# A change to a kernel

A Trainium2 kernel in raw Bass. Each change is traced through the code before it is run; then its result is given, and at the end why.

## The inputs

From the reference program:

~~~python
kernel_name = 'mk_gnn_ffn_d1_gnn_r8_d18d3a'
~~~

The reference program's inputs, by name, type and shape:

~~~text
x: float32 [12500, 256]
src: int32 [200000]
dst: int32 [200000]
edge_weight: float32 [200000]
L0_gnn_c1_w1: float32 [256, 256]
L0_gnn_c1_b1: float32 [256]
L0_gnn_c1_w2: float32 [256, 256]
L0_gnn_c1_b2: float32 [256]
L0_gnn_c1_g: float32 [256]
L0_gnn_c1_b: float32 [256]
L0_gnn_bn1_g: float32 [256]
L0_gnn_bn1_b: float32 [256]
L0_gnn_c2_w1: float32 [256, 256]
L0_gnn_c2_b1: float32 [256]
L0_gnn_c2_w2: float32 [256, 256]
L0_gnn_c2_b2: float32 [256]
L0_gnn_c2_g: float32 [256]
L0_gnn_c2_b: float32 [256]
L0_gnn_bn2_g: float32 [256]
L0_gnn_bn2_b: float32 [256]
L0_ffn_gamma: float32 [256]
L0_ffn_beta: float32 [256]
L0_ffn_Wr: float32 [256, 8]
L0_ffn_br: float32 [8]
L0_ffn_W1: float32 [8, 256, 512]
L0_ffn_b1: float32 [8, 512]
L0_ffn_W2: float32 [8, 512, 256]
L0_ffn_b2: float32 [8, 256]
~~~

## The kernel

This version passes the check below. Parts that the changes do not touch are left out, as marked.

~~~python
from contextlib import ExitStack, contextmanager
import concourse.bass as bass
from concourse import mybir
ALU = mybir.AluOpType
ACT = mybir.ActivationFunctionType
F32 = mybir.dt.float32
F32R = mybir.dt.float32r
BF16 = mybir.dt.bfloat16
I32 = mybir.dt.int32
U32 = mybir.dt.uint32
P = 128
EPS = 1e-5
NODES = 12500
C = 256
CG = C // P
NODE_TILES = -(-NODES // P)
NODES_PAD = NODE_TILES * P
EDGES = 200000
EDGE_TILES = -(-EDGES // P)
STEPS = EDGE_TILES + NODE_TILES - 1
STEP_CHUNKS = -(-STEPS // P)
EDGE_ROWS = STEP_CHUNKS * P
RING = 16
# ... lines 24 to 45 stand in the diff
GROUP = 7
GROUPS = NODE_TILES // GROUP
assert GROUPS * GROUP == NODE_TILES and GROUPS % 2 == 0
EXPERTS = 8
HIDDEN = 512
HG = HIDDEN // P
# ... lines 52 to 55 left out
TABLE_ROWS = TABLE_TILES * P
OUT_ROWS = NODES_PAD + P
def gate(eng, sem, value, passed):
    eng.wait_ge(sem, value)
    eng.sem_inc(passed, 1)
@contextmanager
def phase(nc, name):
    held = []
    def semaphore(n):
        held.append(nc.alloc_semaphore(name=f"{name}_{n}"))
        return held[-1]
    with ExitStack() as ctx:
        yield (lambda n, shape, dt: ctx.enter_context(nc.sbuf_tensor(f"{name}_{n}", shape, dt)),
               lambda n, shape, dt: ctx.enter_context(nc.psum_tensor(f"{name}_{n}", shape, dt)),
               semaphore, ctx)
    nc.clear_and_free_semaphores(held)
    nc.all_engine_barrier()
def plan_tiles(nc, d, t):
    with phase(nc, "pt") as (sb, ps, sem, ctx):
# ... lines 75 to 80 stand in the diff
        f_src = sb("f_src", [P, K, P], F32)
        f_dst = sb("f_dst", [P, K, P], F32)
        wide_tiles = ps("wide_tiles", [P, 512], F32)
        turned = ps("turned", [P, 4, 512], F32)
        s_iota = sem("iota")
        s_chain = sem("chain")
        s_exceeding = sem("exceeding")
        s_wide = sem("wide")
        s_list = sem("list")
        s_row = sem("row")
        s_rows = [sem(f"rows{a}") for a in range(3)]
        s_float = [sem(f"float{a}") for a in range(2)]
        s_turned = sem("turned")
# ... lines 94 to 98 left out
        s_columns = sem("columns")
        groups = [(a, c, min(c + 4, K)) for a in range(3) for c in range(0, K, 4)]
        block = ctx.enter_context(nc.Block())
        @block.sync
        def _(sp):
# ... lines 104 to 112 left out
            sp.dma_start(t["step_nodes"][0:1, :], d["step_list"].rearrange("(a n) -> a n", a=1)).then_inc(s_row, 16)
# ... lines 114 to 118 left out
            sp.wait_ge(s_row, 16)
# ... lines 120 to 122 left out
        def _(pool):
            pool.memset(t["ident"][:], 0.0).then_inc(s_ident, 1)
# ... lines 125 to 130 stand in the diff
            pool.iota(t["iota_i"][:], [[1, P]], base=0, channel_multiplier=0).then_inc(s_iota, 1)
            pool.memset(t["zeros"][:], 0.0).then_inc(s_pad, 1)
# ... lines 133 to 135 left out
            pool.affine_select(out=t["before"][:], in_=t["ones"][:], compare_op=ALU.is_gt, fill=0.0, base=0,
                               pattern=[[1, P]], channel_multiplier=-1).then_inc(s_pad, 1)
        @block.vector
        def _(dve):
            n = [0]
            def link(ins):
                n[0] += 1
                ins.then_inc(s_chain, 1)
                dve.wait_ge(s_chain, n[0])
            dve.memset(t["edge_dst"][:, EDGE_ROWS:], 0.0)
            dve.memset(t["edge_w"][:, EDGE_ROWS:], 0.0)
            dve.wait_ge(s_rows[0], 16)
            dve.tensor_copy(f_src[:], g_src[:]).then_inc(s_float[0], 1)
# ... lines 149 to 157 stand in the diff
            dve.wait_ge(s_wide, 1)
            dve.tensor_scalar(t["wide"][:], wide_tiles[0:1, 0:1], 0.5, None, ALU.is_gt).then_inc(s_mask, 1)
            for g, (a, c0, c1) in enumerate(groups):
                dve.wait_ge(s_turned, g + 1)
                dest = (t["edge_src"], t["edge_dst"], t["edge_w"])[a]
                dve.tensor_copy(dest[:, c0 * P:c1 * P], turned[:, g % 4, 0:(c1 - c0) * P]).then_inc(s_out, 1)
        @block.tensor
        def _(pe):
            pe.wait_ge(s_pad, 2)
            pe.wait_ge(s_exceeding, 1)
            pe.matmul(wide_tiles[:, 0:1], t["ones"][:], exceeding[:], start=True, stop=True).then_inc(s_wide, 1)
# ... lines 169 to 182 left out
def plan_steps(nc, d, t):
    with phase(nc, "pl") as (sb, ps, sem, ctx):
        K = STEP_CHUNKS
# ... lines 186 to 200 left out
        g_dst = sb("g_dst", [P, K, P], I32)
# ... lines 202 to 205 left out
        turned = ps("turned", [P, 4, 512], F32)
        s_in = sem("in")
        s_iota = sem("iota")
# ... lines 209 to 212 left out
        s_node = sem("node")
        s_list = sem("list")
        s_row = sem("row")
        s_rows = [sem(f"rows{a}") for a in range(3)]
        s_float = [sem(f"float{a}") for a in range(2)]
        s_turned = sem("turned")
        s_out = sem("out")
        groups = [(a, c, min(c + 4, K)) for a in range(3) for c in range(0, K, 4)]
        block = ctx.enter_context(nc.Block())
        @block.sync
        def _(sp):
            with nc.allow_non_contiguous_dma(reason="one word of each row, 1664 in all"):
                sp.dma_start(last_dst[:], d["dst"].rearrange("(c p) e -> p c e", p=P)[:, :, P - 1]).then_inc(s_in, 16)
            sp.wait_ge(s_node, 1)
            with nc.allow_non_contiguous_dma(reason="1664 words"):
                sp.dma_start(d["step_list"].rearrange("(c p) -> p c", p=P), step_node_i[:]).then_inc(s_list, 16)
            sp.wait_ge(s_list, 16)
        @block.scalar
        def _(act):
            act.wait_ge(s_list, 16)
            act.dma_start(t["step_nodes"][0:1, :], d["step_list"].rearrange("(a n) -> a n", a=1)).then_inc(s_row, 16)
            act.wait_ge(s_row, 16)
        @block.gpsimd
        def _(pool):
            pool.iota(tile_no_i[:], [[P, K]], base=1, channel_multiplier=1).then_inc(s_iota, 1)
            pool.iota(step_row_i[:], [[1, K * P]], base=0, channel_multiplier=0).then_inc(s_iota, 1)
            pool.wait_ge(s_tile, 2)
            for c in range(K):
                for a, (rows, dest) in enumerate(((d["src"], g_src), (d["dst"], g_dst), (d["ew"], g_ew))):
                    pool.indirect_dma_start(dest[:, c, :], None, rows,
                                            bass.IndirectOffsetOnAxis(ap=step_tile_i[:, c:c + 1], axis=0)
                                            ).then_inc(s_rows[a], 16)
# ... lines 245 to 247 left out
            def link(ins):
                n[0] += 1
                ins.then_inc(s_chain, 1)
                dve.wait_ge(s_chain, n[0])
# ... lines 252 to 281 left out
        def _(pe):
# ... lines 283 to 287 left out
            last.then_inc(s_count, 1)
            for g, (a, c0, c1) in enumerate(groups):
# ... lines 290 to 296 left out
                    pe.wait_ge(s_out, g - 3)
                rows = (f_src, f_dst, g_ew)[a]
# ... lines 299 to 304 stand in the diff
        x = sb("x", [P, 2, G, C], F32)
        stats = sb("stats", [P, G, 6], F32)
        moments = sb("moments", [P, G, 2], F32)
# ... lines 308 to 314 left out
        turned = ps("turned", [P, 3, 512], F32)
        product = ps("product", [P, 4, 512], F32)
        s_w = sem("s_w")
# ... lines 318 to 326 left out
        s_product = sem("s_product")
        s_biased = sem("s_biased")
# ... lines 329 to 334 stand in the diff
        block = ctx.enter_context(nc.Block())
        @block.sync
        def _(sp):
            sp.dma_start(w1[:], d["c1_w1"].rearrange("(k p) c -> p k c", p=P)).then_inc(s_w, 16)
            sp.dma_start(b1[:], d["c1_b1"].partition_broadcast(P)).then_inc(s_w, 16)
            sp.sem_inc(s_xn, 2 * G)
            with sp.Fori(0, GROUPS // 2) as i:
# ... lines 342 to 348 stand in the diff
            dve.sem_inc(s_biased, 4)
            def normalize(i, g, u):
                gate(dve, s_x[u], i * 16 + 16, passed)
                for j in range(G):
                    dve.bn_stats(stats[:, j, :], x[:, u, j, :]).then_inc(s_stat, 1)
                for j in range(G):
                    gate(dve, s_stat, g * G + j + 1, passed)
                    dve.bn_aggr(moments[:, j, :], stats[:, j, :]).then_inc(s_aggr, 1)
                gate(dve, s_aggr, (g + 1) * G, passed)
                dve.tensor_scalar(moments[:, :, 1], moments[:, :, 1], EPS, None, ALU.add).then_inc(s_var, 1)
            def scale(i, g, u):
# ... lines 360 to 391 left out
                pool.memset(t["sums"][:, :, tile * P:(tile + tiles) * P], 0.0)
# ... lines 393 to 463 left out
def sum_messages(nc, d, t, source, name, first_step, rounds):
    with phase(nc, name) as (sb, ps, sem, ctx):
        messages = sb("messages", [P, RING, C], F32)
        indices = sb("indices", [P, 2, HALF], I32)
        onehot = sb("onehot", [P, LEAD, P], F32)
        partial = ps("partial", [P, SUM_BANKS, 512], F32)
        s_message = [sem(f"s_message{k}") for k in range(RING)]
        s_index = sem("s_index")
        s_onehot = sem("s_onehot")
        s_multiplied = sem("s_multiplied")
        s_added = sem("s_added")
        passed = sem("passed")
        sums = t["sums"]
        block = ctx.enter_context(nc.Block())
        @block.sync
        def _(sp):
            sp.wait_ge(s_added, SUM_BANKS + rounds * RING)
        @block.scalar
        def _(act):
            with act.Fori(0, rounds) as i:
                for half in range(2):
                    first = i * RING + half * HALF
                    gate(act, s_multiplied, first + HALF, passed)
                    act.activation(indices[:, half, :], t["edge_src"][:, bass.ds(first_step + first, HALF)],
                                   ACT.Copy).then_inc(s_index, 1)
        @block.gpsimd
        def _(pool):
            with pool.Fori(0, rounds) as i:
                for k in range(RING):
                    if k % HALF == 0:
                        gate(pool, s_index, i * 2 + k // HALF + 1, passed)
                    pool.indirect_dma_start(messages[:, k, :], None, source,
                                            bass.IndirectOffsetOnAxis(ap=indices[:, k // HALF, k % HALF:k % HALF + 1],
                                                                      axis=0)).then_inc(s_message[k], 16)
# ... lines 498 to 512 left out
        def _(dve):
            def build(slot, step):
                return dve.tensor_scalar(onehot[:, slot, :], t["iota"][:], t["edge_dst"][:, bass.ds(first_step + step, 1)],
                                         t["edge_w"][:, bass.ds(first_step + step, 1)], ALU.is_equal, ALU.mult)
# ... lines 517 to 519 left out
            regs = [dve.alloc_register(f"{name}_node{k}") for k in range(4)]
            with dve.Fori(0, rounds) as i:
                for k in range(RING):
                    n = i * RING + k
                    if k % 4 == 0:
                        dve.load(regs, t["step_nodes"][0:1, bass.ds(first_step + n, 4)])
                        nodes = [dve.snap(r, min_val=0, max_val=NODES_PAD - 1) for r in regs]
                    where = sums[:, :, bass.ds(nodes[k % 4], P)]
                    dve.wait_ge(s_multiplied, RING + n + 1)
                    dve.wait_ge(s_added, SUM_BANKS + n)
                    dve.tensor_tensor(where, where, partial[:, k % SUM_BANKS, 0:C].rearrange("p (g n) -> p g n", g=CG),
                                      ALU.add).then_inc(s_added, 1)
# ... lines 532 to 679 stand in the diff
        s_chain = sem("s_chain")
# ... lines 681 to 749 stand in the diff
        def _(pool):
            for n in range(2):
                pool.wait_ge(s_var, n + 1)
                for co in range(CG):
                    pool.tensor_tensor(moments[:, co, 1:2], moments[:, co, 1:2], t["minus_half"][:],
                                       ALU.pow).then_inc(s_rstd, 1)
        @block.vector
        def _(dve):
            n = [0]
            def link(ins):
# ... lines 760 to 792 stand in the diff
        TILES = 4
        a = sb("a", [P, U, CG, COLS], F32)
        biased = sb("biased", [P, U, TILES, C], F32)
        h = sb("h", [P, U, TILES, C], F32)
        w1 = sb("w1", [P, CG, C], F32)
# ... lines 798 to 803 stand in the diff
        s_h = sem("s_h")
        s_stored = [sem(f"s_stored{u}") for u in range(U)]
        passed = sem("passed")
        h_view = d["h2"].rearrange("(n p) c -> p n c", p=P)
        LAST = NODE_TILES - CHUNKS * TILES
        block = ctx.enter_context(nc.Block())
        def over_chunks(eng, body):
            with eng.Fori(0, CHUNKS // U) as i:
                for u in range(U):
                    body(i, i * U + u, u, TILES)
            body(CHUNKS // U, CHUNKS, 0, LAST)
        @block.sync
        def _(sp):
            sp.dma_start(w1[:], d["c2_w1"].rearrange("(k p) c -> p k c", p=P)).then_inc(s_w, 16)
            sp.dma_start(b1[:], d["c2_b1"].partition_broadcast(P)).then_inc(s_w, 16)
            for u in range(U):
                sp.sem_inc(s_stored[u], 16)
            def store(i, chunk, u, tiles):
# ... lines 822 to 828 stand in the diff
        @block.scalar
        def _(act):
            act.preload_act_table(ACT.Relu)
            def norm(i, chunk, u, tiles):
                gate(act, s_product, (chunk + 1) * TILES, passed)
                for k in range(CG):
                    act.activation(a[:, u, k, 0:tiles * P], t["sums"][:, k, bass.ds(chunk * COLS, tiles * P)],
                                   ACT.Relu, bias=t["bn_shift"][:, k:k + 1],
                                   scale=t["bn_scale"][:, k:k + 1]).then_inc(s_a, 1)
# ... lines 838 to 865 left out
                dve.tensor_scalar(t["sums"][:, :, bass.ds(chunk * COLS, tiles * P)],
                                  t["zeros"][:, 0:1].unsqueeze(1).to_broadcast([P, CG, tiles * P]), 0.0, None, ALU.add)
            over_chunks(dve, bias)
        @block.gpsimd
        def _(pool):
            def relu(i, chunk, u, tiles):
                for j in range(tiles):
                    gate(pool, s_biased, TILES + chunk * TILES + j + 1, passed)
                    if j == 0:
                        gate(pool, s_stored[u], i * 16 + 16, passed)
                    pool.tensor_scalar(h[:, u, j, :], biased[:, u, j, :], 0.0, None, ALU.max).then_inc(s_h, 1)
            over_chunks(pool, relu)
def route_tokens(nc, d, t):
    with phase(nc, "rt") as (sb, ps, sem, ctx):
        G, E, N = GROUP, EXPERTS, GROUPS
# ... lines 881 to 886 left out
        turned = sb("turned", [P, 2, C], F32)
        node_down = sb("node_down", [P, NODE_TILES], F32)
        stats = sb("stats", [P, G, 6], F32)
        moments = sb("moments", [P, 2, G, 2], F32)
# ... lines 891 to 897 stand in the diff
        logits = sb("logits", [P, G, E], F32)
        top = sb("top", [P, G, E], F32)
        which = sb("which", [P, G, E], U32)
        which_f = sb("which_f", [P, G, E], F32)
        experts_i = sb("experts_i", [P, G, E], I32)
# ... lines 903 to 905 left out
        both = sb("both", [P, G, E], F32)
# ... lines 907 to 921 left out
        s_w = sem("s_w")
# ... lines 923 to 942 left out
        s_column = sem("s_column")
# ... lines 944 to 954 left out
        block = ctx.enter_context(nc.Block())
        @block.sync
        def _(sp):
            def load(g):
                if g >= 2:
                    sp.wait_ge(s_x1, g - 1)
                sp.dma_start(x[:, g % 2, :, :], x_view[:, g * G:(g + 1) * G, :]).then_inc(s_x[g % 2], 16)
# ... lines 962 to 1113 left out
            def link(ins):
                n[0] += 1
                ins.then_inc(s_chain, 1)
                dve.wait_ge(s_chain, n[0])
# ... lines 1118 to 1234 left out
def list_tiles(nc, d, t):
    with phase(nc, "lt") as (sb, ps, sem, ctx):
        E, L = EXPERTS, FFN_LIST
# ... lines 1238 to 1241 left out
        base = sb("base", [P, E], F32)
# ... lines 1243 to 1247 left out
        first = sb("first", [P, L], F32)
        after = sb("after", [P, L], F32)
        after_i = sb("after_i", [P, 2, L], I32)
        s_counts = sem("s_counts")
        s_iota = sem("s_iota")
        s_chain = sem("s_chain")
        block = ctx.enter_context(nc.Block())
# ... lines 1255 to 1265 left out
        def _(pe):
            pe.matmul(counts_ps[:, 0:E], t["ones"][:], t["chosen_by"][:], start=True, stop=True).then_inc(s_counts, 1)
        @block.gpsimd
        def _(pool):
            pool.iota(tile_i[:], [[1, L]], base=0, channel_multiplier=0).then_inc(s_iota, 1)
# ... lines 1271 to 1273 left out
            def link(ins):
                n[0] += 1
                ins.then_inc(s_chain, 1)
                dve.wait_ge(s_chain, n[0])
# ... lines 1278 to 1307 left out
ROWS_HELD = 6
# ... lines 1309 to 1313 left out
def run_experts(nc, d, t):
    with phase(nc, "ffn") as (sb, ps, sem, ctx):
        E = EXPERTS
        w1, w2, b1, b2 = (t[f"ffn_{n}"] for n in ("w1", "w2", "b1", "b2"))
        w1_high = sb("w1_high", [P, E * CG * HIDDEN], F32R)
        w2_high = sb("w2_high", [P, E * HG * C], F32R)
        w1_low, w2_low = w1[:].bitcast(F32R), w2[:].bitcast(F32R)
        table = sb("table", [P, TABLES, 2], I32)
        rows = sb("rows", [P, ROWS_HELD, C], F32)
# ... lines 1323 to 1337 left out
        s_high = sem("s_high")
# ... lines 1339 to 1356 left out
        passed = sem("passed")
        block = ctx.enter_context(nc.Block())
# ... lines 1359 to 1363 left out
            def load(tile, k):
                first = sp.value_load(t["tile_slot"][0:1, bass.ds(tile, 1)], min_val=0, max_val=TABLE_ROWS - P)
                sp.dma_start(table[:, k, :], d["table"][bass.ds(first, P), :]).then_inc(s_table[k], 16)
# ... lines 1367 to 1508 left out
        def _(dve):
# ... lines 1510 to 1541 left out
            with dve.Fori(0, FFN_ROUNDS) as i:
                for k in range(F):
# ... lines 1544 to 1552 left out
                    split_hidden(s + 1, 1 - q)
                    dve.wait_ge(s_two, 2 + s + 1)
# ... lines 1555 to 1560 stand in the diff
        t = {
            "ident": sb("ident", [P, P], F32),
            "ones": sb("ones", [P, P], F32),
            "before": sb("before", [P, P], F32),
# ... lines 1565 to 1567 left out
            "iota": sb("iota", [P, P], F32),
            "bn_scale": sb("bn_scale", [P, CG], F32),
            "bn_shift": sb("bn_shift", [P, CG], F32),
            "gamma": sb("gamma", [P, CG], F32),
            "beta": sb("beta", [P, CG], F32),
            "chosen_by": sb("chosen_by", [P, EXPERTS], F32),
            "wide": sb("wide", [1, 1], I32),
# ... lines 1575 to 1580 stand in the diff
        with ExitStack() as edges:
            for name, dt in (("edge_src", I32), ("edge_dst", F32), ("edge_w", F32)):
                t[name] = edges.enter_context(nc.sbuf_tensor(name, [P, STEP_ROOM], dt))
            t["step_nodes"] = edges.enter_context(nc.sbuf_tensor("step_nodes", [1, EDGE_ROWS], I32))
            with nc.sbuf_tensor("pad_slots", [P, TABLE_ROWS // P, 2], I32) as pad:
                t["pad_slots"] = pad
                plan_tiles(nc, d, t)
            wide = nc.values_load(t["wide"][0:1, 0:1], min_val=0, max_val=1)
            with nc.If(wide > 0):
# ... lines 1590 to 1603 stand in the diff
                           ("b2", EXPERTS * C)):
# ... lines 1605 to 1647 left out
~~~

## The check

Each version is built for the chip and then run in the instruction-level simulator with its race detector on. The run must end, and the outputs must be finite and agree with the reference within bounds. A version can fail by a data race, a semaphore race, a deadlock, NaN or inf, wrong values, a read of memory that it has not written, or a refusal by the build. The simulator fills memory that was never written with NaN and refuses most reads of bytes that still belong to an earlier tile.

## Change 1, to the kernel above

~~~diff
--- before.py
+++ after.py
@@ -24,22 +24,25 @@
 HALF = RING // 2
 SUM_BANKS = 4
 LEAD = 4
-ROUNDS = -(-EDGE_TILES // RING)
-MORE_ROUNDS = EDGE_ROWS // RING - ROUNDS
 assert EDGE_ROWS % RING == 0 and EDGE_ROWS >= STEPS and RING % SUM_BANKS == 0 and RING % LEAD == 0
-STEP_ROOM = EDGE_ROWS + LEAD
-TURN = 87
-BY_ROW = (70, 86)
-TURN_RING = 17
-TURN_BANKS = 3
-TURN_CHECK = 5
+STEP_ROOM = EDGE_ROWS + 2 * LEAD
+TURN = 32
+FETCHED = TURN - 1
+HALVES = ((0, 16), (16, FETCHED))
+TURN_BANKS = 4
+TURN_ONEHOTS = 8
 TURNS = -(-EDGE_TILES // TURN)
-ROW_SEMS = 4
+SHARE = P // 2
 ROW_BATCH = 16
-assert TURNS % 2 == 0 and TURN % TURN_BANKS == 0 and (TURN - len(BY_ROW)) % TURN_RING == 0
-MORE_FIRST = TURNS * TURN
-MORE_SUMS = -(-(STEPS - MORE_FIRST) // RING)
-assert MORE_FIRST + MORE_SUMS * RING <= EDGE_ROWS
+assert TURN % TURN_BANKS == 0 and TURN % TURN_ONEHOTS == 0 and SHARE % ROW_BATCH == 0
+ALL_ROUNDS = EDGE_ROWS // RING
+Z_COLS = 256
+Z_CHUNKS = TURNS
+Z_REST = NODES - (Z_CHUNKS - 1) * Z_COLS
+Z_AT = 16
+Z_PRODUCT = Z_AT + TURN_BANKS
+Z_STATS = Z_PRODUCT + 8
+assert 0 < Z_REST <= Z_COLS and Z_STATS < TURN
 COLS = 512
 CHUNKS = NODES // COLS
 REST = NODES - CHUNKS * COLS
@@ -75,6 +78,10 @@
         K = STEP_CHUNKS
         exceeds = sb("exceeds", [P, K], F32)
         exceeding = sb("exceeding", [P, 1], F32)
+        due_i = sb("due_i", [P, K], I32)
+        due = sb("due", [P, K], F32)
+        first_dst = sb("first_dst", [P, K], F32)
+        late = sb("late", [P, K], F32)
         g_src = sb("g_src", [P, K, P], I32)
         g_dst = sb("g_dst", [P, K, P], I32)
         g_ew = sb("g_ew", [P, K, P], F32)
@@ -125,6 +132,8 @@
             pool.wait_ge(s_ident, 1)
             pool.affine_select(out=t["ident"][:], in_=t["ident"][:], compare_op=ALU.not_equal, fill=1.0, base=0,
                                pattern=[[-1, P]], channel_multiplier=1).then_inc(s_ident, 1)
+            pool.iota(due_i[:], [[P * Z_COLS // TURN, K]], base=-Z_AT * Z_COLS // TURN,
+                      channel_multiplier=Z_COLS // TURN).then_inc(s_iota, 1)
             pool.iota(t["pad_slots"][:, :, 0], [[1, TABLE_ROWS // P]], base=0,
                       channel_multiplier=TABLE_ROWS // P).then_inc(s_iota, 1)
             pool.memset(t["pad_slots"][:, :, 1], 0).then_inc(s_iota, 1)
@@ -149,9 +158,13 @@
             dve.wait_ge(s_rows[1], 16)
             link(dve.tensor_tensor(f_dst[:], g_dst[:], g_dst[:, :, 0:1].to_broadcast([P, K, P]), ALU.subtract))
             dve.tensor_scalar(exceeds[:], f_dst[:, :, P - 1], float(P), None, ALU.is_ge).then_inc(s_float[1], 1)
+            link(dve.tensor_copy(first_dst[:], g_dst[:, :, 0]))
+            dve.wait_ge(s_iota, 4)
+            link(dve.tensor_scalar(due[:], due_i[:], float((Z_CHUNKS - 1) * Z_COLS), None, ALU.min))
+            link(dve.tensor_tensor(late[:], first_dst[:], due[:], ALU.is_lt))
             dve.wait_ge(s_float[1], 1)
-            dve.tensor_reduce(exceeding[:], exceeds[:], mybir.AxisListType.X, ALU.add).then_inc(s_exceeding, 1)
-            dve.wait_ge(s_iota, 3)
+            link(dve.tensor_tensor(late[:], late[:], exceeds[:], ALU.add))
+            dve.tensor_reduce(exceeding[:], late[:], mybir.AxisListType.X, ALU.add).then_inc(s_exceeding, 1)
             dve.tensor_copy(t["iota"][:], t["iota_i"][:]).then_inc(s_mask, 1)
             dve.tensor_scalar(t["pad_slots"][:, :, 0], t["pad_slots"][:, :, 0], P - 1, NODES_PAD,
                               ALU.bitwise_and, ALU.bitwise_or).then_inc(s_mask, 1)
@@ -299,6 +312,14 @@
                 for c in range(c0, c1):
                     last = pe.transpose(turned[:, g % 4, (c - c0) * P:(c - c0 + 1) * P], rows[:, c, :], t["ident"][:])
                 last.then_inc(s_turned, 1)
+LAYER_LOADS = 6
+def load_layer(nc, sp, d, t, layer, loaded):
+    sp.dma_start(t["w2"][:], d[layer + "_w2"].rearrange("(k p) c -> p k c", p=P)).then_inc(loaded, 16)
+    columns = (layer + "_b2", layer + "_g", layer + "_b", BATCH_NORM[layer] + "_g", BATCH_NORM[layer] + "_b")
+    with nc.allow_non_contiguous_dma(reason="256 words, one for each channel"):
+        for n, name in enumerate(columns):
+            sp.dma_start(t["columns"][:, n, :], d[name].rearrange("(k p) -> p k", p=P)).then_inc(loaded, 16)
+BATCH_NORM = {"c1": "bn1", "c2": "bn2"}
 def project_input(nc, d, t):
     with phase(nc, "pi") as (sb, ps, sem, ctx):
         G = GROUP
@@ -329,6 +350,7 @@
         s_h = sem("s_h")
         s_stored = [sem("s_stored0"), sem("s_stored1")]
         s_half = sem("s_half")
+        s_layer = sem("s_layer")
         passed = sem("passed")
         x_view = d["x"].rearrange("(n p) c -> p n c", p=P)
         h_view = d["h"].rearrange("(n p) c -> p n c", p=P)
@@ -342,7 +364,9 @@
                 for u in range(2):
                     sp.wait_ge(s_xn, (i * 2 + u + 1) * G)
                     sp.dma_start(x[:, u, :, :], x_view[:, bass.ds((i * 2 + u) * G, G), :]).then_inc(s_x[u], 16)
+            load_layer(nc, sp, d, t, "c1", s_layer)
             sp.wait_ge(s_w, 32)
+            sp.wait_ge(s_layer, 16 * LAYER_LOADS)
         @block.vector
         def _(dve):
             dve.wait_ge(s_w, 32)
@@ -532,148 +556,202 @@
                     build(k % LEAD, n + LEAD).then_inc(s_onehot, 1)
 def sum_by_turns(nc, d, t, source, name):
     with phase(nc, name) as (sb, ps, sem, ctx):
-        gathered = [p for p in range(TURN) if p not in BY_ROW]
-        ring_of = {p: n % TURN_RING for n, p in enumerate(gathered)}
-        use_of = {p: n // TURN_RING for n, p in enumerate(gathered)}
-        USES = len(gathered) // TURN_RING
-        messages = sb("messages", [P, TURN_RING, C], F32)
-        by_row = sb("by_row", [P, len(BY_ROW), C], F32)
-        row_index = sb("row_index", [1, len(BY_ROW), P], I32)
-        indices = sb("indices", [P, 2, TURN], I32)
-        onehot = sb("onehot", [P, TURN_BANKS, P], F32)
+        messages = sb("messages", [P, TURN, C], F32)
+        row_index = sb("row_index", [1, 2, SHARE], I32)
+        indices = sb("indices", [P, TURN], I32)
+        onehot = sb("onehot", [P, TURN_ONEHOTS, P], F32)
         partial = ps("partial", [P, TURN_BANKS, 512], F32)
-        s_message = [sem(f"s_message{k}") for k in range(TURN_RING)]
-        s_row = [[sem(f"s_row{b}_{n}") for n in range(ROW_SEMS)] for b in range(len(BY_ROW))]
-        s_column = [sem(f"s_column{b}") for b in range(len(BY_ROW))]
+        z = ps("z", [P, CG, Z_COLS], F32)
+        s_message = [sem(f"s_message{k}") for k in range(FETCHED)]
+        s_row = [sem("s_row_sp"), sem("s_row_act")]
+        s_column = [sem("s_column_sp"), sem("s_column_act")]
         s_index = sem("s_index")
         s_onehot = sem("s_onehot")
         s_multiplied = sem("s_multiplied")
         s_added = sem("s_added")
+        s_z = sem("s_z")
+        s_z_stats = sem("s_z_stats")
+        s_z_biased = sem("s_z_biased")
         passed = sem("passed")
         sums = t["sums"]
         block = ctx.enter_context(nc.Block())
+        def fetch_column(eng, b, turn):
+            with nc.allow_non_contiguous_dma(reason="one word of each partition"):
+                eng.dma_start(row_index[0:1, b, :],
+                              t["edge_src"][b * SHARE:(b + 1) * SHARE, bass.ds(turn * TURN + FETCHED, 1)]
+                              ).then_inc(s_column[b], 16)
         def fetch_rows(eng, regs, b, turn):
-            step = turn * TURN + BY_ROW[b]
-            with nc.allow_non_contiguous_dma(reason="one word of each partition"):
-                eng.dma_start(row_index[0:1, b, :], t["edge_src"][:, bass.ds(step, 1)]).then_inc(s_column[b], 16)
-            gate(eng, s_column[b], (turn + 1) * 16, passed)
-            for first in range(0, P, ROW_BATCH):
+            gate(eng, s_column[b], turn * 16 + 16, passed)
+            for first in range(0, SHARE, ROW_BATCH):
                 eng.load(regs, row_index[0:1, b, first:first + ROW_BATCH])
                 for n in range(ROW_BATCH):
                     node = eng.snap(regs[n], min_val=0, max_val=NODES_PAD - 1)
-                    eng.dma_start(by_row[first + n:first + n + 1, b, :], source[bass.ds(node, 1), :]
-                                  ).then_inc(s_row[b][n % ROW_SEMS], 16)
-        def row_registers(eng):
-            return [eng.alloc_register(f"{name}_row{n}") for n in range(ROW_BATCH)]
+                    row = b * SHARE + first + n
+                    eng.dma_start(messages[row:row + 1, FETCHED, :], source[bass.ds(node, 1), :]
+                                  ).then_inc(s_row[b], 16)
+            fetch_column(eng, b, turn + 1)
         @block.sync
         def _(sp):
-            regs = row_registers(sp)
-            fetch_rows(sp, regs, 1, 0)
-            with sp.Fori(0, TURNS - 1) as i:
-                gate(sp, s_multiplied, i * TURN + (TURN + BY_ROW[1] + 1), passed)
-                fetch_rows(sp, regs, 1, i + 1)
+            regs = [sp.alloc_register(f"{name}_row{n}") for n in range(ROW_BATCH)]
+            fetch_column(sp, 0, 0)
+            with sp.Fori(0, TURNS) as i:
+                gate(sp, s_multiplied, (i + 1) * TURN, passed)
+                fetch_rows(sp, regs, 0, i)
+            sp.wait_ge(s_column[0], 16 * (TURNS + 1))
             sp.wait_ge(s_added, TURN_BANKS + TURNS * TURN)
         @block.scalar
         def _(act):
-            def copy_indices(turn, u):
-                act.activation(indices[:, u, :], t["edge_src"][:, bass.ds(turn * TURN, TURN)],
+            def copy_indices(turn, first, end):
+                act.activation(indices[:, first:end], t["edge_src"][:, bass.ds(turn * TURN + first, end - first)],
                                ACT.Copy).then_inc(s_index, 1)
-            regs = row_registers(act)
-            copy_indices(0, 0)
-            copy_indices(1, 1)
-            fetch_rows(act, regs, 0, 0)
-            def turn_of(i, u):
-                gate(act, s_multiplied, i * TURN + (TURN + BY_ROW[0] + 1), passed)
-                fetch_rows(act, regs, 0, i + 1)
-                gate(act, s_multiplied, (i + 2) * TURN, passed)
-                copy_indices(i + 2, u)
-            with act.Fori(0, TURNS // 2 - 1) as r:
-                for u in range(2):
-                    turn_of(r * 2 + u, u)
-            act.wait_ge(s_multiplied, (TURNS - 1) * TURN + BY_ROW[0] + 1)
-            fetch_rows(act, regs, 0, TURNS - 1)
+            regs = [act.alloc_register(f"{name}_row{n}") for n in range(ROW_BATCH)]
+            for first, end in HALVES:
+                copy_indices(0, first, end)
+            fetch_column(act, 1, 0)
+            def add_bias(chunk):
+                gate(act, s_z, chunk + 1, passed)
+                for co in range(CG):
+                    act.activation(sums[:, co, bass.ds(chunk * Z_COLS, Z_COLS)], z[:, co, :], ACT.Identity,
+                                   bias=t["columns"][:, 0, co:co + 1]).then_inc(s_z_biased, 1)
+            def turn_of(i, with_chunk):
+                gate(act, s_multiplied, (i + 1) * TURN, passed)
+                fetch_rows(act, regs, 1, i)
+                for first, end in HALVES:
+                    gate(act, s_multiplied, (i + 1) * TURN + end, passed)
+                    copy_indices(i + 1, first, end)
+                    if first == 0 and with_chunk:
+                        add_bias(i - 1)
+            turn_of(0, False)
+            with act.Fori(1, TURNS) as i:
+                turn_of(i, True)
+            act.wait_ge(s_column[1], 16 * (TURNS + 1))
         @block.gpsimd
         def _(pool):
-            with pool.Fori(0, TURNS // 2) as r:
-                for u in range(2):
-                    i = r * 2 + u
-                    gate(pool, s_index, i + 1, passed)
-                    for n, p in enumerate(gathered):
-                        if n % TURN_CHECK == 0:
-                            last = n + TURN_CHECK - 1 - TURN_RING
-                            before = gathered[last] + TURN if last >= 0 else gathered[last]
-                            gate(pool, s_multiplied, i * TURN + (before + 1), passed)
-                        pool.indirect_dma_start(messages[:, ring_of[p], :], None, source,
-                                                bass.IndirectOffsetOnAxis(ap=indices[:, u, p:p + 1], axis=0)
-                                                ).then_inc(s_message[ring_of[p]], 16)
+            with pool.Fori(0, TURNS) as i:
+                for half, (first, end) in enumerate(HALVES):
+                    gate(pool, s_index, i * 2 + half + 1, passed)
+                    for k in range(first, end):
+                        pool.indirect_dma_start(messages[:, k, :], None, source,
+                                                bass.IndirectOffsetOnAxis(ap=indices[:, k:k + 1], axis=0)
+                                                ).then_inc(s_message[k], 16)
         @block.tensor
         def _(pe):
-            pe.sem_inc(s_multiplied, TURN)
-            with pe.Fori(0, TURNS) as i:
-                for p in range(TURN):
-                    n = i * TURN + p
+            def product_of(chunk, turn):
+                pe.wait_ge(s_added, TURN_BANKS + Z_AT + turn * TURN)
+                if not isinstance(turn, int):
+                    pe.wait_ge(s_z_stats, CG + chunk * CG)
+                    pe.wait_ge(s_z_biased, CG + chunk * CG)
+                for co in range(CG):
+                    for k in range(CG):
+                        last = pe.matmul(z[:, co, :], t["w2"][:, k, co * P:(co + 1) * P],
+                                         sums[:, k, bass.ds(chunk * Z_COLS, Z_COLS)],
+                                         start=(k == 0), stop=(k == CG - 1))
+                last.then_inc(s_z, 1)
+            def turn_of(i, with_chunk):
+                for k in range(TURN):
+                    n = i * TURN + k
+                    if k == Z_PRODUCT and with_chunk:
+                        product_of(i - 1, i)
                     pe.wait_ge(s_onehot, n + 1)
                     pe.wait_ge(s_added, n + 1)
-                    if p in BY_ROW:
-                        b = BY_ROW.index(p)
-                        for q in range(ROW_SEMS):
-                            pe.wait_ge(s_row[b][q], (i + 1) * (16 * P // ROW_SEMS))
-                        rows = by_row[:, b, :]
+                    if k == FETCHED:
+                        for b in range(2):
+                            pe.wait_ge(s_row[b], i * (16 * SHARE) + 16 * SHARE)
                     else:
-                        pe.wait_ge(s_message[ring_of[p]], i * (16 * USES) + 16 * (use_of[p] + 1))
-                        rows = messages[:, ring_of[p], :]
+                        pe.wait_ge(s_message[k], i * 16 + 16)
                     for g in range(CG):
-                        last = pe.matmul(partial[:, p % TURN_BANKS, g * P:(g + 1) * P],
-                                         rows[:, g * P:(g + 1) * P], onehot[:, p % TURN_BANKS, :],
+                        last = pe.matmul(partial[:, k % TURN_BANKS, g * P:(g + 1) * P],
+                                         messages[:, k, g * P:(g + 1) * P], onehot[:, k % TURN_ONEHOTS, :],
                                          start=True, stop=True)
                     last.then_inc(s_multiplied, 1)
+            pe.sem_inc(s_multiplied, TURN)
+            pe.sem_inc(s_z_stats, CG)
+            pe.sem_inc(s_z_biased, CG)
+            turn_of(0, False)
+            with pe.Fori(1, TURNS) as i:
+                turn_of(i, True)
         @block.vector
         def _(dve):
             def build(slot, step):
                 return dve.tensor_scalar(onehot[:, slot, :], t["iota"][:], t["edge_dst"][:, bass.ds(step, 1)],
                                          t["edge_w"][:, bass.ds(step, 1)], ALU.is_equal, ALU.mult)
-            dve.sem_inc(s_added, TURN_BANKS)
-            for k in range(TURN_BANKS):
-                build(k, k).then_inc(s_onehot, 1)
-            regs = [dve.alloc_register(f"{name}_node{k}") for k in range(3)]
-            with dve.Fori(0, TURNS) as i:
-                for p in range(TURN):
-                    n = i * TURN + p
-                    if p % 3 == 0:
-                        dve.load(regs, t["step_nodes"][0:1, bass.ds(n, 3)])
+            def statistics(chunk):
+                gate(dve, s_z, chunk + 1, passed)
+                for co in range(CG):
+                    dve.bn_stats(t["z_stats"][:, co, bass.ds(chunk, 1), :].rearrange("p a s -> p (a s)"),
+                                 z[:, co, :]).then_inc(s_z_stats, 1)
+            regs = [dve.alloc_register(f"{name}_node{k}") for k in range(4)]
+            def turn_of(i, with_chunk):
+                for k in range(TURN):
+                    n = i * TURN + k
+                    if k == Z_STATS and with_chunk:
+                        statistics(i - 1)
+                    if k % 4 == 0:
+                        dve.load(regs, t["step_nodes"][0:1, bass.ds(n, 4)])
                         nodes = [dve.snap(r, min_val=0, max_val=NODES_PAD - 1) for r in regs]
-                    where = sums[:, :, bass.ds(nodes[p % 3], P)]
+                    where = sums[:, :, bass.ds(nodes[k % 4], P)]
                     dve.wait_ge(s_multiplied, TURN + n + 1)
                     dve.wait_ge(s_added, TURN_BANKS + n)
                     dve.tensor_tensor(where, where,
-                                      partial[:, p % TURN_BANKS, 0:C].rearrange("p (g n) -> p g n", g=CG),
+                                      partial[:, k % TURN_BANKS, 0:C].rearrange("p (g n) -> p g n", g=CG),
                                       ALU.add).then_inc(s_added, 1)
-                    build(p % TURN_BANKS, n + TURN_BANKS).then_inc(s_onehot, 1)
+                    build(k % TURN_ONEHOTS, n + TURN_ONEHOTS).then_inc(s_onehot, 1)
+            dve.sem_inc(s_added, TURN_BANKS)
+            for k in range(TURN_ONEHOTS):
+                build(k, k).then_inc(s_onehot, 1)
+            turn_of(0, False)
+            with dve.Fori(1, TURNS) as i:
+                turn_of(i, True)
+            dve.wait_ge(s_z_stats, CG * (TURNS))
+def finish_chunks(nc, d, t, layer):
+    with phase(nc, layer + "_fc") as (sb, ps, sem, ctx):
+        sums = t["sums"]
+        z = ps("z", [P, CG, Z_COLS], F32)
+        s_z = sem("s_z")
+        s_z_stats = sem("s_z_stats")
+        s_z_biased = sem("s_z_biased")
+        passed = sem("passed")
+        block = ctx.enter_context(nc.Block())
+        @block.tensor
+        def _(pe):
+            pe.sem_inc(s_z_stats, CG)
+            pe.sem_inc(s_z_biased, CG)
+            with pe.Fori(0, Z_CHUNKS - 1) as chunk:
+                pe.wait_ge(s_z_stats, CG + chunk * CG)
+                pe.wait_ge(s_z_biased, CG + chunk * CG)
+                for co in range(CG):
+                    for k in range(CG):
+                        last = pe.matmul(z[:, co, :], t["w2"][:, k, co * P:(co + 1) * P],
+                                         sums[:, k, bass.ds(chunk * Z_COLS, Z_COLS)],
+                                         start=(k == 0), stop=(k == CG - 1))
+                last.then_inc(s_z, 1)
+        @block.scalar
+        def _(act):
+            with act.Fori(0, Z_CHUNKS - 1) as chunk:
+                gate(act, s_z, chunk + 1, passed)
+                for co in range(CG):
+                    act.activation(sums[:, co, bass.ds(chunk * Z_COLS, Z_COLS)], z[:, co, :], ACT.Identity,
+                                   bias=t["columns"][:, 0, co:co + 1]).then_inc(s_z_biased, 1)
+        @block.vector
+        def _(dve):
+            with dve.Fori(0, Z_CHUNKS - 1) as chunk:
+                gate(dve, s_z, chunk + 1, passed)
+                for co in range(CG):
+                    dve.bn_stats(t["z_stats"][:, co, bass.ds(chunk, 1), :].rearrange("p a s -> p (a s)"),
+                                 z[:, co, :]).then_inc(s_z_stats, 1)
 def normalize_sums(nc, d, t, layer):
     with phase(nc, layer + "_ns") as (sb, ps, sem, ctx):
         U = 2
-        sums = t["sums"]
-        w2 = sb("w2", [P, CG, C], F32)
-        w2_high = sb("w2_high", [P, CG, C], F32R)
-        w2_low = sb("w2_low", [P, CG, C], F32R)
-        high = sb("high", [P, U, CG, COLS], F32R)
-        low = sb("low", [P, U, CG, COLS], F32R)
-        b2 = sb("b2", [P, CG], F32)
-        gains = sb("gains", [P, 2, CG], F32)
-        shifts = sb("shifts", [P, 2, CG], F32)
+        sums, columns = t["sums"], t["columns"]
         stats = sb("stats", [P, CG, CHUNKS + 1, 6], F32)
         moments = sb("moments", [P, CG, 2], F32)
         scale = sb("scale", [P, CG], F32)
         shift = sb("shift", [P, CG], F32)
         product = sb("product", [P, CG], F32)
-        z = ps("z", [P, U * CG, 512], F32)
-        s_w = sem("s_w")
-        s_w_high = sem("s_w_high")
-        s_w_low = sem("s_w_low")
-        s_high = sem("s_high")
-        s_low = sem("s_low")
+        z = ps("z", [P, CG, Z_COLS], F32)
         s_z = sem("s_z")
         s_biased = sem("s_biased")
+        s_z_stats = sem("s_z_stats")
         s_stats = sem("s_stats")
         s_var = sem("s_var")
         s_rstd = sem("s_rstd")
@@ -681,69 +759,33 @@
         s_first = sem("s_first")
         s_relu = sem("s_relu")
         passed = sem("passed")
+        rest = (Z_CHUNKS - 1) * Z_COLS
         block = ctx.enter_context(nc.Block())
         def over_chunks(eng, body):
             with eng.Fori(0, CHUNKS // U) as i:
                 for u in range(U):
-                    body(i * U + u, u, (i * U + u) * COLS, COLS)
-            body(CHUNKS, 0, CHUNKS * COLS, REST)
-        def over_chunks_lagging(eng, split, finish):
-            for u in range(U):
-                split(u, u, u * COLS, COLS)
-            with eng.Fori(1, CHUNKS // U) as i:
-                for u in range(U):
-                    chunk = i * U + u
-                    split(chunk, u, chunk * COLS, COLS)
-                    finish(chunk - U, u, (chunk - U) * COLS, COLS)
-            split(CHUNKS, 0, CHUNKS * COLS, REST)
-            for u in range(U):
-                finish(CHUNKS - U + u, u, (CHUNKS - U + u) * COLS, COLS)
-            finish(CHUNKS, 0, CHUNKS * COLS, REST)
-        @block.sync
-        def _(sp):
-            sp.dma_start(w2[:], d[layer + "_w2"].rearrange("(k p) c -> p k c", p=P)).then_inc(s_w, 16)
-            with nc.allow_non_contiguous_dma(reason="256 words, one for each channel"):
-                sp.dma_start(b2[:], d[layer + "_b2"].rearrange("(k p) -> p k", p=P)).then_inc(s_w, 16)
-                for n, bn in enumerate((layer, {"c1": "bn1", "c2": "bn2"}[layer])):
-                    sp.dma_start(gains[:, n, :], d[bn + "_g"].rearrange("(k p) -> p k", p=P)).then_inc(s_w, 16)
-                    sp.dma_start(shifts[:, n, :], d[bn + "_b"].rearrange("(k p) -> p k", p=P)).then_inc(s_w, 16)
-            sp.wait_ge(s_w, 96)
+                    body(i * U + u, (i * U + u) * COLS, COLS)
+            body(CHUNKS, CHUNKS * COLS, REST)
         @block.tensor
         def _(pe):
-            pe.wait_ge(s_w_low, 1)
-            pe.sem_inc(s_z, U)
-            def product_of(chunk, u, col, cols):
-                pe.wait_ge(s_low, chunk + 1)
-                pe.wait_ge(s_biased, (chunk + 1) * CG)
-                parts = ((w2_high, high), (w2_low, high), (w2_high, low))
-                for co in range(CG):
-                    for k in range(CG):
-                        for n, (w_part, part) in enumerate(parts):
-                            last = pe.matmul(z[:, u * CG + co, 0:cols], w_part[:, k, co * P:(co + 1) * P],
-                                             part[:, u, k, 0:cols], start=(k == 0 and n == 0),
-                                             stop=(k == CG - 1 and n == 2))
-                last.then_inc(s_z, 1)
-            over_chunks(pe, product_of)
+            for co in range(CG):
+                for k in range(CG):
+                    last = pe.matmul(z[:, co, 0:Z_REST], t["w2"][:, k, co * P:(co + 1) * P],
+                                     sums[:, k, rest:rest + Z_REST], start=(k == 0), stop=(k == CG - 1))
+            last.then_inc(s_z, 1)
         @block.scalar
         def _(act):
             act.preload_act_table(ACT.Relu)
-            act.sem_inc(s_biased, U * CG)
-            act.wait_ge(s_w, 96)
-            act.activation(w2_high[:], w2[:], ACT.Copy).then_inc(s_w_high, 1)
-            def split_high(chunk, u, col, cols):
-                gate(act, s_z, chunk + 1, passed)
-                act.activation(high[:, u, :, 0:cols], sums[:, :, bass.ds(col, cols)], ACT.Copy).then_inc(s_high, 1)
-            def add_bias(chunk, u, col, cols):
-                gate(act, s_z, U + chunk + 1, passed)
-                for co in range(CG):
-                    act.activation(sums[:, co, bass.ds(col, cols)], z[:, u * CG + co, 0:cols], ACT.Identity,
-                                   bias=b2[:, co:co + 1]).then_inc(s_biased, 1)
-            def first_norm(chunk, u, col, cols):
+            act.wait_ge(s_z, 1)
+            for co in range(CG):
+                act.activation(sums[:, co, rest:rest + Z_REST], z[:, co, 0:Z_REST], ACT.Identity,
+                               bias=columns[:, 0, co:co + 1]).then_inc(s_biased, 1)
+            def first_norm(chunk, col, cols):
                 for co in range(CG):
                     v = sums[:, co, bass.ds(col, cols)]
                     act.activation(v, v, ACT.Relu, bias=shift[:, co:co + 1],
                                    scale=scale[:, co:co + 1]).then_inc(s_relu, 1)
-            over_chunks_lagging(act, split_high, add_bias)
+            act.wait_ge(s_biased, CG)
             act.wait_ge(s_first, 1)
             over_chunks(act, first_norm)
         @block.gpsimd
@@ -760,33 +802,29 @@
                 n[0] += 1
                 ins.then_inc(s_chain, 1)
                 dve.wait_ge(s_chain, n[0])
-            def statistics(ready, counted_from):
-                def of_chunk(chunk, u, col, cols):
-                    for co in range(CG):
-                        gate(dve, ready, chunk * CG + (counted_from + co + 1), passed)
-                        dve.bn_stats(stats[:, co, bass.ds(chunk, 1), :].rearrange("p a s -> p (a s)"),
-                                     sums[:, co, bass.ds(col, cols)]).then_inc(s_stats, 1)
-                return of_chunk
-            def coefficients(which, to_scale, to_shift):
-                dve.wait_ge(s_stats, (which + 1) * CG * (CHUNKS + 1))
+            def coefficients(which, chunks, to_scale, to_shift):
                 for co in range(CG):
-                    link(dve.bn_aggr(moments[:, co, :], stats[:, co, :, :].rearrange("p a s -> p (a s)")))
+                    link(dve.bn_aggr(moments[:, co, :], chunks[:, co, :, :].rearrange("p a s -> p (a s)")))
                 dve.tensor_scalar(moments[:, :, 1], moments[:, :, 1], EPS, None, ALU.add).then_inc(s_var, 1)
+                if which == 0:
+                    link(dve.tensor_tensor(moments[:, :, 0], moments[:, :, 0], columns[:, 0, :], ALU.add))
                 dve.wait_ge(s_rstd, (which + 1) * CG)
-                link(dve.tensor_tensor(to_scale, gains[:, which, :], moments[:, :, 1], ALU.mult))
+                link(dve.tensor_tensor(to_scale, columns[:, 1 + 2 * which, :], moments[:, :, 1], ALU.mult))
                 link(dve.tensor_tensor(product[:], moments[:, :, 0], to_scale, ALU.mult))
-                return dve.tensor_tensor(to_shift, shifts[:, which, :], product[:], ALU.subtract)
-            def split_low(chunk, u, col, cols):
-                dve.wait_ge(s_high, chunk + 1)
-                dve.tensor_tensor(low[:, u, :, 0:cols], sums[:, :, bass.ds(col, cols)],
-                                  high[:, u, :, 0:cols].bitcast(F32), ALU.subtract).then_inc(s_low, 1)
-            dve.wait_ge(s_w, 96)
-            dve.wait_ge(s_w_high, 1)
-            dve.tensor_tensor(w2_low[:], w2[:], w2_high[:].bitcast(F32), ALU.subtract).then_inc(s_w_low, 1)
-            over_chunks_lagging(dve, split_low, statistics(s_biased, U * CG))
-            coefficients(0, scale[:], shift[:]).then_inc(s_first, 1)
-            over_chunks(dve, statistics(s_relu, 0))
-            coefficients(1, t["bn_scale"][:], t["bn_shift"][:])
+                return dve.tensor_tensor(to_shift, columns[:, 2 + 2 * which, :], product[:], ALU.subtract)
+            def second_statistics(chunk, col, cols):
+                for co in range(CG):
+                    gate(dve, s_relu, chunk * CG + (co + 1), passed)
+                    dve.bn_stats(stats[:, co, bass.ds(chunk, 1), :].rearrange("p a s -> p (a s)"),
+                                 sums[:, co, bass.ds(col, cols)]).then_inc(s_stats, 1)
+            dve.wait_ge(s_z, 1)
+            for co in range(CG):
+                dve.bn_stats(t["z_stats"][:, co, Z_CHUNKS - 1, :], z[:, co, 0:Z_REST]).then_inc(s_z_stats, 1)
+            dve.wait_ge(s_z_stats, CG)
+            coefficients(0, t["z_stats"], scale[:], shift[:]).then_inc(s_first, 1)
+            over_chunks(dve, second_statistics)
+            dve.wait_ge(s_stats, CG * (CHUNKS + 1))
+            coefficients(1, stats, t["bn_scale"][:], t["bn_shift"][:])
 def project_hidden(nc, d, t):
     with phase(nc, "ph") as (sb, ps, sem, ctx):
         U = 2
@@ -798,6 +836,7 @@
         b1 = sb("b1", [P, C], F32)
         product = ps("product", [P, TILES, 512], F32)
         s_w = sem("s_w")
+        s_layer = sem("s_layer")
         s_a = sem("s_a")
         s_product = sem("s_product")
         s_biased = sem("s_biased")
@@ -822,7 +861,9 @@
                 sp.wait_ge(s_h, (chunk + 1) * TILES if tiles == TILES else CHUNKS * TILES + LAST)
                 sp.dma_start(h_view[:, bass.ds(chunk * TILES, tiles), :], h[:, u, 0:tiles, :]
                              ).then_inc(s_stored[u], 16)
+            load_layer(nc, sp, d, t, "c2", s_layer)
             over_chunks(sp, store)
+            sp.wait_ge(s_layer, 16 * LAYER_LOADS)
             sp.wait_ge(s_stored[0], 16 * (CHUNKS // U + 2))
             sp.wait_ge(s_stored[1], 16 * (CHUNKS // U + 1))
             sp.wait_ge(s_w, 32)
@@ -891,7 +932,7 @@
         down = sb("down", [P, 2, G], F32)
         wr = sb("wr", [P, CG, E], F32)
         wr_scaled = sb("wr_scaled", [P, CG, E], F32)
-        beta_wide = sb("beta_wide", [P, CG, P], F32)
+        beta_wide = turned[:, 0, :].rearrange("p (k n) -> p k n", k=CG)
         br = sb("br", [P, G, E], F32)
         bias = sb("bias", [P, G, E], F32)
         minus_half = sb("minus_half", [P, G], F32)
@@ -1555,6 +1596,12 @@
                     dve.wait_ge(s_result, s + 1)
                     dve.tensor_tensor(yb[:, q, :], ps_2[:, q, 0:C], b2[:, bass.ds(expert * C, C)],
                                       ALU.add).then_inc(s_yb, 1)
+def sum_layer(nc, d, t, source, layer, wide):
+    with nc.If(wide > 0):
+        sum_messages(nc, d, t, source, layer + "_all", 0, ALL_ROUNDS)
+        finish_chunks(nc, d, t, layer)
+    with nc.Else():
+        sum_by_turns(nc, d, t, source, layer)
 def kernel_program(nc, d):
     with ExitStack() as ctx:
         sb = lambda n, s, dt: ctx.enter_context(nc.sbuf_tensor(n, s, dt))
@@ -1575,6 +1622,9 @@
             "tile_slot": sb("tile_slot", [1, FFN_LIST], I32),
             "tile_expert": sb("tile_expert", [1, FFN_LIST], I32),
             "tile_after": sb("tile_after", [1, 2, FFN_LIST], I32),
+            "w2": sb("w2", [P, CG, C], F32),
+            "columns": sb("columns", [P, 5, CG], F32),
+            "z_stats": sb("z_stats", [P, CG, Z_CHUNKS, 6], F32),
             "node_mean": sb("node_mean", [P, 2, 2], F32),
             "node_stats": sb("node_stats", [P, NODE_TILES * 2], F32),
         }
@@ -1590,14 +1640,10 @@
                 plan_steps(nc, d, t)
             t["sums"] = edges.enter_context(nc.sbuf_tensor("sums", [P, CG, NODES_PAD + P], F32))
             project_input(nc, d, t)
-            sum_by_turns(nc, d, t, d["h"], "c1")
-            with nc.If(wide > 0):
-                sum_messages(nc, d, t, d["h"], "c1_more", MORE_FIRST, MORE_SUMS)
+            sum_layer(nc, d, t, d["h"], "c1", wide)
             normalize_sums(nc, d, t, "c1")
             project_hidden(nc, d, t)
-            sum_by_turns(nc, d, t, d["h2"], "c2")
-            with nc.If(wide > 0):
-                sum_messages(nc, d, t, d["h2"], "c2_more", MORE_FIRST, MORE_SUMS)
+            sum_layer(nc, d, t, d["h2"], "c2", wide)
             normalize_sums(nc, d, t, "c2")
             route_tokens(nc, d, t)
         for name, size in (("w1", EXPERTS * CG * HIDDEN), ("w2", EXPERTS * HG * C), ("b1", EXPERTS * HIDDEN),
~~~

### Trace

1. The diff, in order.
 - Constants: TURN=32, FETCHED=31, TURN_BANKS=4, TURN_ONEHOTS=8, Z_COLS=256, and STEP_ROOM grows by 4.
 - `plan_tiles`: `due_i`, `due`, `first_dst`, `late`; one more increment of `s_iota`.
 - `load_layer`: fills `t["w2"]` and `t["columns"]`, called in `project_input` and `project_hidden` with `s_layer`.
 - `sum_by_turns`: rewritten, with PSUM `z` and semaphores `s_z`, `s_z_stats`, `s_z_biased`.
 - `finish_chunks`: new. `normalize_sums`: only the rest chunk is multiplied, and the first statistics come from `t["z_stats"]`.
 - `route_tokens`: `beta_wide` becomes a view of `turned[:, 0, :]`.
 - `sum_layer`: If/Else. The table `t` gains `w2`, `columns` and `z_stats`.

2. Constants. EDGE_TILES=1563, NODE_TILES=98, STEPS=1660, EDGE_ROWS=1664, STEP_ROOM=1672. TURNS=49, so 1568 steps are run. Z_REST=12500-48*256=212 and Z_STATS=16+4+8=28<32, so the asserts hold. The furthest one-hot built is 1567+8=1575. The furthest index copied is turn 49, 1568..1598, and the furthest column 1599. All lie below 1664.

3. Can a chunk be multiplied before its last addition? `due` is 1024c+8p-128, that is 8r-128 for row r. At r=32i+16 that is 256i, the end of chunk i-1. A row starting below `due` makes `late` 1, and `wide` selects the other branch. The minimum with 12288 leaves the last chunk to `normalize_sums`. PE waits for `TURN_BANKS + Z_AT + turn*TURN`, for i=1 a value of 52, so steps 0..47 are added. Later windows start at or above 256i. Closed by that wait and the `is_lt` test.

4. `plan_tiles` ordering. Pool now increments `s_iota` for `due_i`, the pad iota, the memset and `iota_i`: four, and DVE waits 4. `first_dst`, `due` and `late` each go through `link`, and `exceeds` is covered by `s_float[1]`. Pool reads nothing of DVE's before its iotas, so no cycle appears here. Clean.

5. Message slots. Act copies half (0,16) of turn i+1 after `(i+1)*TURN + 16`: the initial 32, 32i and 16 more, so slots 0..15 of turn i are consumed. Pool waits `i*2+half+1`: 1, 2 for i=0, and 97, 98 for i=48. The second half waits for step 30 likewise. Each `s_message[k]` has one gather in flight. Slot 31 is refilled after `(i+1)*TURN`, i.e. all of turn i-1, by 64 DMAs from sp (rows 0..63) and 64 from act (rows 64..127). PE waits the full 1024(i+1) on each semaphore, so partial counts cannot release it early. The last value is 50176; the Trainium skill does not say what a semaphore's ceiling is. One-hot slot n%8 is rewritten after step n's `s_multiplied`. These hold.

6. Row index. `fetch_column` for turn+1 is issued after the loads of turn on the same engine, and the loads wait `turn*16+16`. At the end both engines wait 16*50=800, and 50 columns were fetched. Fine.

7. Does the new chain stall? In turn i, PE runs steps 0..15, waits `s_z_stats` and `s_z_biased` for 2+2(i-1), then does the product. For i=1 both are met by PE's own increments of 2. For i=2 it needs DVE's statistics at step 28 and act's bias in turn 1, both before turn 2's product on their queues. DVE at step 28 needs `s_z`≥i, issued before step 16. Act needs 16 steps of the turn, then `s_z`≥i. At i=48 the final `s_z_stats` is 2+96=98=2*49. No cycle.

8. PSUM in `z`. `ps("z", [P, CG, Z_COLS], F32)` is 2*256*4=2048 bytes, one bank, and both `co` halves share it. The second group's start clears the bits of a finished group only, so the values stand. PE rewrites it only after both readers of the previous chunk.

9. Are the two readers of that bank ordered with each other? Act: `gate(act, s_z, chunk + 1, passed)` then `act.activation(sums[...], z[:, co, :], ACT.Identity, ...)`. DVE: `gate(dve, s_z, chunk + 1, passed)` then `dve.bn_stats(..., z[:, co, :])`. Both are released by the same increment. DVE waits for no `s_z_biased`, and act waits for no `s_z_stats`. In the turns, DVE usually arrives later, at step 28, but nothing enforces it.

10. The same pair in `normalize_sums`: `act.wait_ge(s_z, 1)` is followed at once by two activations out of `z[:, co, 0:Z_REST]`, and `dve.wait_ge(s_z, 1)` at once by two `bn_stats` from the same bytes, all 128 partitions. There the overlap is nearly certain. `finish_chunks` repeats it. The Trainium skill's PSUM page states that ScalarE and VectorE may not access one bank × quadrant together, reads against reads included, and that it raises `PSUM_COLLISION` with mostly wrong data for the readers. The removed code had no such pair: its `statistics(s_biased, U * CG)` read `sums` in SBUF after act's increment, and only act read `z`. So the wait that put DVE's statistics behind act's activation went with the removed block.

11. Remaining places. `load_layer` makes six DMAs and 96 is awaited in both phases; the c2 load starts after the c1 normalization phase has ended. Column order b2, g, b, bn g, bn b matches `1 + 2 * which` and `2 + 2 * which`. The z mean gets `columns[:, 0, :]` before `product`, while Pool works on the other word of each pair. Bn counts keep 48*256+212=12500.

12. Space and aliasing. `messages` takes 32 KiB, and the phase stays near 37 KiB beside sums (101376 bytes) and the edge arrays (20064). The persistent growth is 2048+40+2352 bytes. The total of `route_tokens` cannot be formed, and the lines ordering `beta_wide` against `turned` are left out, so no finding rests on them.

13. Weighing. Arithmetic, slot reuse and the wait chain come out consistent. The one unordered pair is act and DVE in the bank of `z`, first reached in turn 1 of layer c1 and met again at the start of `normalize_sums`. Whether the detector treats two reads of a bank as a conflict decides the outcome; by the stated rule it is one. The forecast is a PSUM bank conflict, with passing still quite possible if read pairs are not counted.

Verdict before the run: it fails with a data race (chance of passing: 47 in 100).

### Result

The version failed with a data race.

~~~text
PsumBankConflict: PSUM bank conflict (core 0): Activation READ(c1_z) and the earlier DVE READ(c1_z) both use PSUM bank 4, partitions 0-31, and nothing orders them: the earlier instruction is DVE instruction #575 and engine Activation is only synchronized with DVE instructions through #548.
Prior Instruction I-5357 : DVE BNStats out=[dt.float32@z_stats_set:R[DVE_tmp_5362][[588, 128], [1, 6]]] in=[dt.float32@c1_z_set+256:[[512, 128], [1, 256]]]  update:S[c1_s_z_stats]++1
Current Instruction I-3848 : ACT Activation out=[dt.float32@sums_set:R[Activation_tmp_3846][[25344, 128], [1, 256]]] in=[dt.float32@c1_z_set:[[512, 128], [1, 256]], dt.float32@columns_set:[[10, 128], [1, 1]], 1, 0] func=ActivationFunctionType.Identity  update:S[c1_s_z_biased]++1
~~~

## Trying a fix

Steps 9 and 10 found it: `Activation READ(c1_z)` and DVE's `BNStats`, instruction #575 against #548, share bank 4 unordered. DVE must wait for `s_z_biased`, or `s_biased` in `normalize_sums`, in all three places; act then never waits for step 28.

~~~diff
--- before.py
+++ after.py
@@ -677,5 +677,5 @@
                                          t["edge_w"][:, bass.ds(step, 1)], ALU.is_equal, ALU.mult)
             def statistics(chunk):
-                gate(dve, s_z, chunk + 1, passed)
+                gate(dve, s_z_biased, 2 * CG + chunk * CG, passed)
                 for co in range(CG):
                     dve.bn_stats(t["z_stats"][:, co, bass.ds(chunk, 1), :].rearrange("p a s -> p (a s)"),
@@ -736,5 +736,5 @@
         def _(dve):
             with dve.Fori(0, Z_CHUNKS - 1) as chunk:
-                gate(dve, s_z, chunk + 1, passed)
+                gate(dve, s_z_biased, 2 * CG + chunk * CG, passed)
                 for co in range(CG):
                     dve.bn_stats(t["z_stats"][:, co, bass.ds(chunk, 1), :].rearrange("p a s -> p (a s)"),
@@ -818,5 +818,5 @@
                     dve.bn_stats(stats[:, co, bass.ds(chunk, 1), :].rearrange("p a s -> p (a s)"),
                                  sums[:, co, bass.ds(col, cols)]).then_inc(s_stats, 1)
-            dve.wait_ge(s_z, 1)
+            dve.wait_ge(s_biased, CG)
             for co in range(CG):
                 dve.bn_stats(t["z_stats"][:, co, Z_CHUNKS - 1, :], z[:, co, 0:Z_REST]).then_inc(s_z_stats, 1)
~~~

PE gives `s_z_biased` its first 2, so chunk 0 needs 4 and chunk 47 needs 98, which act reaches. Act follows `s_z`, so DVE still follows the product, and PE's wait on `s_z_stats` keeps act's next read behind DVE. Act needs only 16 steps of the turn, before DVE's step 28, so no cycle forms. The main risk left is a later fault, such as `beta_wide` over `turned`; passing is likelier than not. Chance of passing: 77 in 100.

The patched version passed the check.

The run confirms the order of the two reads in `sum_by_turns`; no run tested a hunk alone, `finish_chunks` lies in the branch that the failing run did not take, and nothing ran on a chip. The patch cures the fault and gives up the overlap of the two engines' reads. "Act needs only 16 steps" is false: `s_z` needs 20, which is still before step 28, so no cycle forms. "Never waits for step 28" holds for that chunk's bias, not for act's later waits.

## Why change 1 failed

The deciding rule is on the Trainium skill's PSUM page: ScalarE and VectorE may not access one bank × quadrant at the same time, even when both only read. Overlapping reads harm a chip too, with mostly wrong reader data; in the turns the overlap depends on timing. Before the change one engine alone read the product from PSUM, and the statistics came from SBUF after the bias had been added.

The trace in hindsight. Steps 9 and 10 decided it, and the result settles step 13's open doubt, since the checker does report a read pair.

Step 7 is false in two places. `product_of` stands at `k == Z_PRODUCT`, which is 20, so PE runs steps 0..19 of the turn before it, not 0..15, and `s_z` is raised before step 20, not before step 16. Its conclusion stands: DVE reads at step 28, and Activation's wait `(i + 1) * TURN + 16`, for i=1 the value 80, is met because PE has raised 32+52=84 when it stands before turn 1's product.

Step 9's "DVE usually arrives later" is not borne out by the one pair reported, where the DVE read is the earlier; that nothing enforces an order is right. Step 12 kept its findings off the left-out lines, and the space it could not total was no obstacle, since the version built. Step 10's pairs were not reached by the failing run, so its "nearly certain" overlap was not shown; the patched version orders them as well.

To carry over. When a change makes two engines access one PSUM bank × quadrant, reads against reads included, check that a completion increment orders one behind the other, directly or through a third engine; a shared wait on the matmul orders neither reader behind the other.
